# A change to a kernel

A Trainium2 kernel in raw Bass. Each change is traced through the code before it is run; then its result is given, and at the end why.

## The inputs

From the reference program:

~~~python
kernel_name = 'mk_lm_tower_d1_tok_ids512_r4_e1dd5a'
~~~

The reference program's inputs, by name, type and shape:

~~~text
x: int32 [16, 256]
L0_tok_pos_table: float32 [512, 128]
L0_tok_nest_table: float32 [16, 128]
L0_tok_seg_table: float32 [8, 128]
L0_tok_W: float32 [384, 128]
L0_attn_w_qkv: float32 [1536, 128]
L0_attn_w_out: float32 [128, 512]
L0_attn_b_out: float32 [128]
L0_attn_proj: float32 [64, 64]
L0_ffn_Wg: float32 [128, 8]
L0_ffn_bg: float32 [8]
L0_ffn_W1: float32 [8, 128, 512]
L0_ffn_b1: float32 [8, 512]
L0_ffn_W2: float32 [8, 512, 128]
L0_ffn_b2: float32 [8, 128]
~~~

## The kernel

This version passes the check below. Parts that the changes do not touch are left out, as marked.

~~~python
from contextlib import ExitStack
import concourse.bass as bass
from concourse import mybir
class Steps:
    def __init__(self, eng, sem):
        self.eng, self.sem, self.base, self.count = eng, sem, 0, 0
    def done(self, instruction):
        self.add(instruction)
        self.wait()
    def add(self, instruction):
        instruction.then_inc(self.sem, 1)
        self.count += 1
    def wait(self):
        self.eng.wait_ge(self.sem, self.base + self.count)
def span(start, size):
    return slice(start, start + size) if isinstance(start, int) else bass.ds(start, size)
def wait(eng, sem, count):
    if not isinstance(count, int) or count > 0:
        eng.wait_ge(sem, count)
def lm_tower_kernel(nc, x, pos_table, nest_table, seg_table, tok_w, w_qkv, w_out, b_out, proj,
                    w_gate, b_gate, w_one, b_one, w_two, b_two, out):
    f32 = mybir.dt.float32
    f32r = mybir.dt.float32r
    bf16 = mybir.dt.bfloat16
    i32 = mybir.dt.int32
    u32 = mybir.dt.uint32
    ALU = mybir.AluOpType
    ACT = mybir.ActivationFunctionType
    AX = mybir.AxisListType
    B, S = x.shape
    P = 128
    D = tok_w.shape[1]
    SEQS = B
    TILES = B * S // P
    HEADS, DH = 8, 64
    HC = HEADS // 2
    HD = HEADS * DH
    NNEST, NSEG = nest_table.shape[0], seg_table.shape[0]
    E = w_gate.shape[1]
    E_BITS = (E - 1).bit_length()
    FF = w_one.shape[2]
    FC = FF // P
    TOP = 2
    LN_EPS, D_EPS, TOP_EPS = 1e-5, 1e-4, 0.01
    SLOT = 32
    PARTS = 3
    TR = SLOT * PARTS
    CHOICES = TOP * B * S
    CAP = B * S + P
    FTILES = CHOICES // P + E
    EMPTY = E * CAP
    EMPTIES = FTILES - CHOICES // P
    SLOTS = EMPTY + EMPTIES * P
    ROW = D + 2 * E
    PLACES = CHOICES + E * P + EMPTIES * P
    L0, L1 = 4, SEQS - 2
    LAST = (SEQS - 2, SEQS - 1)
    RING = 6
    DIGITS = RING + 3
    LOW_DIGITS = 24 // E_BITS
    def live(n, count=SEQS):
        return not isinstance(n, int) or 0 <= n < count
    def sequences(eng, step, body, per=None):
# ... lines 64 to 78 left out
        def load(group):
            if groups is None:
                return [None] * DIGITS
            word = eng.value_load(groups[0:1, span(group, 1)], min_val=0, max_val=E ** DIGITS - 1)
            return [eng.snap((word >> (E_BITS * k)) & (E - 1)) for k in range(DIGITS)]
# ... lines 84 to 102 left out
    with ctx:
        def sb(name, shape, dt=f32):
            return ctx.enter_context(nc.sbuf_tensor(name, shape, dt))
        def pb(name, shape):
            return ctx.enter_context(nc.psum_tensor(name, shape, f32))
        def sem(name):
            return ctx.enter_context(nc.semaphore(name))
        ident = sb("ident", [P, P])
        before = sb("before", [P, P], bf16)
# ... lines 112 to 155 left out
        qkv_lo = sb("qkv_lo", [P, 3, HD], f32r)
        tokens = sb("tokens", [B, S], i32)
        zeros = sb("zeros", [B, S])
        delta = sb("delta", [B, S])
# ... lines 160 to 162 left out
        nesting = sb("nesting", [B, S], bf16)
        seg_count = sb("seg_count", [B, S], i32)
        seg_int = sb("seg_int", [B, S], i32)
        segments = sb("segments", [B, S], bf16)
        row_of = sb("row_of", [TR, B * S], bf16)
# ... lines 168 to 172 left out
        xhat = sb("xhat", [P, 2, 2, D])
        xT_hi = sb("xT_hi", [P, 2, S], f32r)
        xT_lo = sb("xT_lo", [P, 2, S], f32r)
        qk_max = sb("qk_max", [P, 2, HEADS])
        q_prime = sb("q_prime", [P, 2, HD])
        k_prime = sb("k_prime", [P, 2, HD])
        v_ones = sb("v_ones", [P, 2, HEADS, DH + 1])
        context = sb("context", [P, 2, HC, 2, DH + 1])
        qT = sb("qT", [P, 2, HC, P])
        d_sum = sb("d_sum", [P, HEADS])
        d_inv = sb("d_inv", [P, HEADS])
        heads_out = sb("heads_out", [P, 2, HD])
        oT = sb("oT", [P, 2, HC, P])
        h = sb("h", [P, TILES, D])
        stats2 = sb("stats2", [P, 2, 6])
        moments2 = sb("moments2", [P, 2, 2, 2])
        rstd2 = sb("rstd2", [P, 2, 2])
        shift2 = sb("shift2", [P, 2, 2])
        rows = sb("rows", [P, 2, 2, ROW])
        x2T = sb("x2T", [P, 2, S])
        logits = sb("logits", [P, 2, E])
        top = sb("top", [P, 2, E])
        top_id = sb("top_id", [P, 2, E], u32)
        below = sb("below", [P, 2, E])
        exps = sb("exps", [P, 2, E])
        chosen = sb("chosen", [P, 2, TOP, E])
        chosen_w = sb("chosen_w", [P, 2, TOP, E])
        chosen_at = sb("chosen_at", [P, 2, TOP, E])
        mask = sb("mask", [P, 2, E], bf16)
        last_denom = sb("last_denom", [P, 2])
        last_weight = sb("last_weight", [P, 2, TOP])
        last_chosen_w = sb("last_chosen_w", [P, 2, TOP, E])
        partial = sb("partial", [P, 2, E])
        denom = sb("denom", [P, 2])
        second_at = sb("second_at", [P, 2, E])
        weight = sb("weight", [P, 2, TOP])
        next_row = sb("next_row", [P, E])
        row_at = sb("row_at", [P, 2, E])
        row_id = sb("row_id", [P, 2, 2, TOP], i32)
        rows_used = sb("rows_used", [P, E])
        rows_up = sb("rows_up", [P, E], i32)
        tiles_of = sb("tiles_of", [P, E], i32)
        tiles_to = sb("tiles_to", [P, E])
        shift_at = sb("shift_at", [P, E + 1])
        shift_by = sb("shift_by", [P, E])
        past = qT[:, :, :, :].rearrange("p a c t -> p (a c t)")[:, 0:FTILES * E].rearrange("p (n e) -> p n e", e=E)
        past_by = oT[:, :, :, :].rearrange("p a c t -> p (a c t)")[:, 0:FTILES * E].rearrange("p (n e) -> p n e", e=E)
        expert_f = sb("expert_f", [P, FTILES])
        first_f = sb("first_f", [P, FTILES])
        tile_expert = sb("tile_expert", [P, FTILES + 2 * RING])
        digit = sb("digit", [P, RING])
        digits = sb("digits", [P, FTILES // RING, RING])
        low_word = sb("low_word", [P, FTILES // RING], i32)
        high_digit = sb("high_digit", [P, FTILES // RING], i32)
        group_f = sb("group_f", [P, FTILES // RING])
        group_experts = sb("group_experts", [P, FTILES // RING], i32)
        tile_row = sb("tile_row", [P, FTILES], i32)
        pad_at = sb("pad_at", [P, E], i32)
        spent = qkv_rows[:, :, :].rearrange("p a c -> p (a c)")
        slot_rows = spent[:, 0:RING * ROW].rearrange("p (a r) -> p a r", a=RING)
        y = heads_out[:, :, :].rearrange("p a c -> p (a c)")[:, 0:RING * D].rearrange("p (a d) -> p a d", a=RING)
        sT_hi = sb("sT_hi", [P, 2, P], f32r)
        sT_lo = sb("sT_lo", [P, 2, P], f32r)
        hidden = q_prime[:, :, :]
        hT = k_prime[:, :, :].rearrange("p a (c t) -> p a c t", c=FC)
        y_biased = spent[:, RING * ROW:RING * ROW + 2 * D].rearrange("p (a d) -> p a d", a=2)
        slot_w = sb("slot_w", [P, RING, 1])
        place = sb("place", [P, RING, 1], i32)
        Y_TILES = 8
        y_first = w1_all[:, :, :].rearrange("p e (t d) -> p (e t) d", d=D)
        y_second = b1_all[:, :].rearrange("p (t d) -> p t d", d=D)
        ps_q = pb("ps_q", [P, HD])
        ps_k = pb("ps_k", [P, HD])
        ps_vc = pb("ps_vc", [P, HD])
        ps_qT = pb("ps_qT", [P, HD])
        ps_out = pb("ps_out", [P, 2, HD])
        ps_oy = pb("ps_oy", [P, HD])
        ps_ln = pb("ps_ln", [P, HD])
        ps_ctx = ps_vc[:, 0:HC * (DH + 1)].rearrange("p (c d) -> p c d", c=HC)
        ps_slot, ps_up, ps_hT, ps_y = ps_ln, (ps_q, ps_k), ps_qT, (ps_oy, ps_vc)
        ids_dram = nc.dram_tensor("ids_dram", [2, B, S], bf16)
        slots_dram = nc.dram_tensor("slots_dram", [SLOTS, ROW], f32)
        y_dram = nc.dram_tensor("y_dram", [PLACES, D], f32)
# ... lines 256 to 265 left out
        s_vec = sem("vector_chain")
# ... lines 267 to 290 left out
        s_y, s_h2 = sem("y_done"), sem("h2_ready")
        s_mom2, s_rstd2 = sem("moments2_ready"), sem("rstd2_ready")
        s_xhat2 = sem("xhat2_ready")
        s_x2T, s_x2Tr = sem("x2T_done"), sem("x2T_ready")
        s_lg, s_lgr = sem("logits_done"), sem("logits_read")
        s_below, s_exps = sem("logits_below_top"), sem("gate_exps_ready")
        s_mask = sem("mask_ready")
        s_rank, s_rankr = sem("ranks_done"), sem("ranks_read")
        s_id = sem("row_ids_ready")
        s_weighed, s_last_weighed = sem("weights_ready"), sem("last_weights_ready")
        s_slots = [sem(f"rows_in_slots{a}") for a in range(2)]
        s_w1h, s_w1l = sem("w1_hi_ready"), sem("w1_lo_ready")
        s_empty = sem("empty_rows_in_slots")
# ... lines 304 to 309 left out
        s_up, s_hid = sem("up_done"), sem("hidden_ready")
        s_hT, s_hTr = sem("hidden_T_done"), sem("hidden_T_ready")
        s_down, s_yb = sem("down_done"), sem("y_biased_ready")
        s_meta, s_yr = sem("slot_weights_ready"), sem("y_ready")
        s_placed = [sem(f"y_in_dram{a}") for a in range(RING)]
        s_back = [sem(f"y_in{c}") for c in range(TILES // Y_TILES)]
        s_tot = sem("total_ready")
        s_out = sem("out_written")
        block = ctx.enter_context(nc.Block())
        EMB_DMAS, ATT_DMAS, FFN_DMAS, GATE_DMAS = 8, 4, 3, 2
        def pad(eng, half):
            eng.wait_ge(s_pad_at, 1)
            for e in range(half, E, 2):
                at = eng.value_load(pad_at[0:1, e:e + 1], min_val=0, max_val=EMPTY - P)
                eng.dma_start(slots_dram[bass.ds(at, P), :], pad_rows[:, e, :]).then_inc(s_pad, 16)
        def weighed(eng, p):
            if isinstance(p, int) and p in LAST:
                eng.wait_ge(s_last_weighed, p - LAST[0] + 1)
            else:
                wait(eng, s_weighed, p + 1)
        @block.sync
        def _(sp):
            sp.dma_start(tokens[:, :], x[:, :]).then_inc(s_tok, 16)
            sp.dma_start(tok_rows[:, :, :], tok_w.rearrange("(a p) h -> p a h", p=P)).then_inc(s_emb_w, 16)
            sp.dma_start(pos_rows[:, :, :], pos_table[0:S, :].rearrange("(a p) h -> p a h", p=P)).then_inc(s_emb_w, 16)
            sp.wait_ge(s_zero, 1)
            for r in range(PARTS):
                sp.dma_start(nest_rows[SLOT * r:SLOT * r + NNEST, :], nest_table[:, :]).then_inc(s_emb_w, 16)
                sp.dma_start(seg_rows[SLOT * r + NNEST:SLOT * r + NNEST + NSEG, :], seg_table[:, :])\
                    .then_inc(s_emb_w, 16)
            for r in range(2):
# ... lines 341 to 360 left out
            sp.wait_ge(s_const, 1)
            sp.dma_start(slots_dram[EMPTY:SLOTS, :].rearrange("(n p) r -> p n r", p=P), empty_rows[:, :, :])\
                .then_inc(s_empty, 16)
            pad(sp, 0)
# ... lines 365 to 367 left out
            for a in range(2):
                sp.wait_ge(s_slots[a], 16 * 2 * TOP * SEQS // 2)
            def load_slots(n, at):
                sp.dma_start(slot_rows[:, n % RING, :], slots_dram[bass.ds(at, P), :]).then_inc(s_slot[n % RING], 16)
            for n in range(RING):
                load_slots(n, sp.value_load(tile_row[0:1, n:n + 1], min_val=0, max_val=SLOTS - P))
            def load_ahead(n, a, i, before, after):
                if live(n, FTILES) and live(n + RING, FTILES):
                    sp.wait_ge(s_meta, n + 1)
                    at = sp.value_load(tile_row[0:1, span(n + RING, 1)], min_val=0, max_val=SLOTS - P)
                    sp.dma_start(slot_rows[:, a, :], slots_dram[bass.ds(at, P), :]).then_inc(s_slot[a], 16)
            slot_tiles(sp, load_ahead)
            for a in range(RING):
# ... lines 381 to 388 left out
        def _(pool):
# ... lines 390 to 414 left out
            for r in range(RING):
                nc.gpsimd.memset(digit[:, r:r + 1], float(E ** r))
            step.done(nc.gpsimd.memset(before[:, :], 1.0))
            nc.gpsimd.affine_select(out=before[:, :], in_=before[:, :], compare_op=ALU.is_gt, fill=0.0, base=0,
# ... lines 419 to 430 left out
            step.done(nc.gpsimd.memset(empty_rows[:, :, :], 0.0))
            nc.gpsimd.iota(pad_rows[:, :, D + E:ROW], [[P, E], [0, E]], base=CHOICES, channel_multiplier=1,
                           allow_small_or_imprecise_dtypes=True)
            nc.gpsimd.iota(empty_rows[:, :, D + E:ROW], [[P, EMPTIES], [0, E]], base=CHOICES + E * P,
                           channel_multiplier=1, allow_small_or_imprecise_dtypes=True).then_inc(s_const, 1)
            def take_wait():
                step.wait()
                step.add(nc.gpsimd.tensor_tensor(spare[:, :], minus_half[:, :], ln_eps[:, :], ALU.add))
            def scale_and_shift(p, a, mom, rs, sh, mom_sem, out_sem):
                pool.wait_ge(mom_sem, p + 1)
                step.done(nc.gpsimd.tensor_tensor(rs[:, a, :], mom[:, a, :, 1], ln_eps[:, :], ALU.add))
                step.done(nc.gpsimd.tensor_tensor(rs[:, a, :], rs[:, a, :], minus_half[:, :], ALU.pow))
                step.done(nc.gpsimd.tensor_tensor(sh[:, a, :], mom[:, a, :, 0], rs[:, a, :], ALU.mult))
                nc.gpsimd.tensor_tensor(sh[:, a, :], zero[:, :], sh[:, a, :], ALU.subtract).then_inc(out_sem, 1)
            def weigh(p, a):
                pool.wait_ge(s_exps, p + 1)
                terms, width = exps, E // 2
                while width:
                    step.done(nc.gpsimd.tensor_tensor(partial[:, :, 0:width], terms[:, :, 0:width],
                                                      terms[:, :, width:2 * width], ALU.add))
                    terms, width = partial, width // 2
                step.done(nc.gpsimd.tensor_tensor(denom[:, :], partial[:, :, 0], top_eps[:, :], ALU.mult))
                step.done(nc.gpsimd.tensor_tensor(denom[:, :], denom[:, :], exps[:, :, 1], ALU.add))
                step.done(nc.gpsimd.tensor_tensor(denom[:, :], denom[:, :], one[:, :], ALU.add))
                step.done(nc.gpsimd.tensor_tensor(weight[:, :, 0], denom[:, :], minus_one[:, :], ALU.pow))
                pool.wait_ge(s_mask, p + 1)
                step.add(nc.gpsimd.tensor_tensor(second_at[:, :, :], chosen[:, :, 1, :],
                                                 second[:, None, :].to_broadcast([P, 2, E]), ALU.mult))
                step.done(nc.gpsimd.tensor_tensor(weight[:, :, 1], weight[:, :, 0], exps[:, :, 1], ALU.mult))
                nc.gpsimd.tensor_tensor(rows[:, a, :, D + E:ROW], second_at[:, :, :],
                                        token_id[:, span(2 * p, 2), None].to_broadcast([P, 2, E]), ALU.add)
                step.done(nc.gpsimd.tensor_tensor(chosen_w[:, :, :, :], chosen[:, :, :, :],
                                                  weight[:, :, :, None].to_broadcast([P, 2, TOP, E]), ALU.mult))
                nc.gpsimd.tensor_tensor(rows[:, a, :, D:D + E], chosen_w[:, :, 0, :], chosen_w[:, :, 1, :],
                                        ALU.add).then_inc(s_weighed, 1)
            def scatter(p, a):
                pool.wait_ge(s_id, p + 1)
                take_wait()
                for j in range(2):
                    for k in range(TOP):
                        nc.gpsimd.indirect_dma_start(
                            slots_dram[:, :], bass.IndirectOffsetOnAxis(row_id[:, a, j, k:k + 1], 0),
                            rows[:, a, j, :], None).then_inc(s_slots[a], 16)
            def sequence(p, a, half):
                if live(p - 3):
                    if isinstance(p, int) and p - 3 in LAST:
                        pool.wait_ge(s_last_weighed, p - 3 - LAST[0] + 1)
                    else:
                        weigh(p - 3, 1 - a)
                        if isinstance(p, int) and p == SEQS:
                            scale_and_shift(p - 1, 1 - a, moments2, rstd2, shift2, s_mom2, s_rstd2)
                        pool.wait_ge(s_weighed, p - 2)
                    scatter(p - 3, 1 - a)
                if live(p + 2):
                    scale_and_shift(p + 2, a, moments, rstd, shift, s_mom, s_rstd)
                if live(p - 1) and not (isinstance(p, int) and p == SEQS):
                    scale_and_shift(p - 1, 1 - a, moments2, rstd2, shift2, s_mom2, s_rstd2)
                if live(p):
                    pool.wait_ge(s_w1h, p + 1)
                    at = span(p * (E * FF // SEQS), E * FF // SEQS)
                    nc.gpsimd.tensor_tensor(w1_lo[:, at], w1_all[:, :, :].rearrange("p e f -> p (e f)")[:, at],
                                            w1_hi[:, at].bitcast(f32), ALU.subtract).then_inc(s_w1l, 1)
            sequences(pool, step, sequence, 34)
            def place_y(n, a, i, before, after):
                if live(n, FTILES):
                    pool.wait_ge(s_yr, n + 1)
                    take_wait()
                    nc.gpsimd.indirect_dma_start(
                        y_dram[:, :], bass.IndirectOffsetOnAxis(place[:, a, :], 0),
                        y[:, a, :], None).then_inc(s_placed[a], 16)
            slot_tiles(pool, place_y, step, RING)
        @block.scalar
        def _(act):
# ... lines 504 to 519 left out
            def xT_high(p, a):
                act.wait_ge(s_xT, p + 1)
                wait(act, s_v, 2 * p - 2)
                nc.scalar.activation(xT_hi[:, a, :], ps_ln[:, 0:S], ACT.Copy).then_inc(s_xh, 1)
            def q_exp(t, a):
                act.wait_ge(s_qs, t + 1)
                nc.scalar.activation(q_prime[:, a, :], q_prime[:, a, :], ACT.Exp).then_inc(s_qp, 1)
            def k_exp(t, a):
                act.wait_ge(s_ks, t + 1)
                nc.scalar.activation(k_prime[:, a, :], k_prime[:, a, :], ACT.Exp).then_inc(s_kp, 1)
            def v_copy(t, a):
                act.wait_ge(s_v, t + 1)
                wait(act, s_c, t - 1)
                nc.scalar.activation(v_ones[:, a, :, 0:DH], ps_vc[:, :].rearrange("p (h d) -> p h d", h=HEADS),
                                     ACT.Copy).then_inc(s_vo, 1)
            def qT_copy(t, a):
                act.wait_ge(s_qT, t + 1)
                wait(act, s_o, t - 1)
                nc.scalar.activation(qT[:, a, :, :], ps_qT[:, :], ACT.Copy).then_inc(s_qTr, 1)
            def context_copy(t, a):
                act.wait_ge(s_c, t + 1)
                nc.scalar.activation(context[0:DH, a, :, 0, :], ps_ctx[0:DH], ACT.Copy)
                nc.scalar.activation(context[DH:P, a, :, 1, :], ps_ctx[DH:P], ACT.Copy).then_inc(s_cr, 1)
            def oT_copy(t, a):
                act.wait_ge(s_oT, t + 1)
                nc.scalar.activation(oT[:, a, :, :], ps_oy[:, :], ACT.Copy).then_inc(s_oTr, 1)
            def x2T_copy(p, a):
                act.wait_ge(s_x2T, p + 1)
                nc.scalar.activation(x2T[:, a, :], ps_ln[:, 0:S], ACT.Copy).then_inc(s_x2Tr, 1)
            def w1_high(p):
                at = span(p * (E * FF // SEQS), E * FF // SEQS)
                nc.scalar.activation(w1_hi[:, at], w1_all[:, :, :].rearrange("p e f -> p (e f)")[:, at],
                                     ACT.Copy).then_inc(s_w1h, 1)
            def normalize(p, a, rs, sh, dst, rstd_sem, out_sem):
                act.wait_ge(rstd_sem, p + 1)
                for k in range(2):
                    last = nc.scalar.activation(dst(k), h[:, span(2 * p + k, 1), :].rearrange("p o d -> p (o d)"),
                                                ACT.Identity, bias=sh[:, a, k:k + 1], scale=rs[:, a, k:k + 1])
                last.then_inc(out_sem, 1)
            def sequence(p, a, half):
                for j in range(2):
                    t = 2 * p + j
                    if j == 1 and live(p - 2):
                        x2T_copy(p - 2, a)
                    if live(p):
                        context_copy(t, j)
                    if live(t - 1, TILES):
                        oT_copy(t - 1, 1 - j)
                    if live(t + 1, TILES):
                        q_exp(t + 1, 1 - j)
                    if j == 0 and live(p + 1):
                        xT_high(p + 1, 1 - a)
                    if live(t + 1, TILES):
                        k_exp(t + 1, 1 - j)
                    if j == 0 and live(p - 2):
                        wait(act, s_slots[a], 16 * 2 * TOP * (half - 1))
                        normalize(p - 2, a, rstd2, shift2, lambda k: rows[:, a, k, 0:D], s_rstd2, s_xhat2)
                    if live(t + 1, TILES):
                        v_copy(t + 1, 1 - j)
                    if live(t + 1, TILES):
                        qT_copy(t + 1, 1 - j)
                    if j == 1 and live(p - 2):
                        act.wait_ge(s_below, p - 1)
                        weighed(act, p - 3)
                        nc.scalar.activation(exps[:, :, :], below[:, :, :], ACT.Exp).then_inc(s_exps, 1)
                    if j == 1 and live(p + 2):
                        wait(act, s_xT, p + 1)
                        normalize(p + 2, a, rstd, shift, lambda k: xhat[:, a, k, :], s_rstd, s_xhat)
                    if j == 1 and live(p):
                        w1_high(p)
            act.wait_ge(s_ctx0, 3)
            act.wait_ge(s_w1, 16)
# ... lines 592 to 594 left out
            def slot_tile(n, a, i, before, after):
# ... lines 596 to 599 left out
                if live(n - 2, FTILES):
                    b = (a - 2) % RING
                    act.wait_ge(s_yb, n - 1)
                    if live(n - 2 - RING, FTILES):
                        act.wait_ge(s_placed[b], 16 * (i if b == a - 2 else i - 1))
                    nc.scalar.activation(y[:, b, :], y_biased[:, b % 2, :], ACT.Copy,
                                         scale=slot_w[:, b, :]).then_inc(s_yr, 1)
                if live(n + 3, FTILES):
                    act.wait_ge(s_sT, n + 4)
                    wait(act, s_up, n + 2)
                    nc.scalar.activation(sT_hi[:, (a + 1) % 2, :], ps_slot[:, 0:P], ACT.Copy).then_inc(s_sh, 1)
            slot_tiles(act, slot_tile)
            for c in range(TILES // Y_TILES):
# ... lines 613 to 618 left out
        def _(dve):
# ... lines 620 to 638 left out
            step.done(nc.vector.tensor_scalar(seg_int[:, :], seg_count[:, :], NSEG - 1, None, ALU.bitwise_and))
            nc.vector.tensor_scalar(segments[:, :], seg_int[:, :], float(NNEST), None, ALU.add).then_inc(s_ids, 1)
            dve.wait_ge(s_wT, 1)
            step.done(nc.vector.tensor_copy(pos_part[:, :, :], ps_oy[:, 0:2 * D].rearrange("p (a d) -> p a d", a=2)))
# ... lines 643 to 661 left out
            def hot(p, a):
                wait(dve, s_emb, p - 1)
                nc.vector.tensor_scalar(one_hot[:, a, :], row_of[:, span(p * S, S)], table_id[:, 0:1], None,
                                        ALU.is_equal).then_inc(s_hot, 1)
            def stats_of(p, st):
                for j in range(2):
                    last = nc.vector.bn_stats(st[:, j, :], h[:, span(2 * p + j, 1), :].rearrange("p o d -> p (o d)"))
                step.add(last)
            def moments_of(a, st, mom, out_sem):
                for j in range(2):
                    last = nc.vector.bn_aggr(mom[:, a, j, :], st[:, j, :])
                last.then_inc(out_sem, 1)
            def embed(p, a):
                dve.wait_ge(s_emb, p + 1)
                nc.vector.tensor_tensor(h[:, span(2 * p, 2), :], ps_ln[:, 0:S].rearrange("p (a d) -> p a d", a=2),
                                        pos_part[:, :, :], ALU.add).then_inc(s_h, 1)
            def xT_low(p, a):
                dve.wait_ge(s_xh, p + 1)
                nc.vector.tensor_tensor(xT_lo[:, a, :], ps_ln[:, 0:S], xT_hi[:, a, :].bitcast(f32),
                                        ALU.subtract).then_inc(s_xl, 1)
            def head_max(t, ps, n, done_sem):
                dve.wait_ge(done_sem, t + 1)
                step.add(nc.vector.tensor_reduce(qk_max[:, n, :], ps[:, :].rearrange("p (h f) -> p h f", h=HEADS),
                                                 AX.X, ALU.max))
            def subtract_max(t, a, ps, dst, n, free_sem, out_sem):
                wait(dve, free_sem, t - 1)
                nc.vector.tensor_tensor(dst[:, a, :].rearrange("p (h f) -> p h f", h=HEADS),
                                        ps[:, :].rearrange("p (h f) -> p h f", h=HEADS),
                                        qk_max[:, n, :, None].to_broadcast([P, HEADS, DH]),
                                        ALU.subtract).then_inc(out_sem, 1)
            heads = ps_out[:, :, 0:HC * (DH + 1)].rearrange("p r (c d) -> p r c d", c=HC)
            def divisor(t):
                dve.wait_ge(s_o, t + 1)
                step.add(nc.vector.tensor_scalar(d_sum[:, :].rearrange("p (r c) -> p r c", r=2), heads[:, :, :, DH],
                                                 D_EPS, None, ALU.add))
            def invert():
                step.add(nc.vector.reciprocal(d_inv[:, :], d_sum[:, :]))
            def divide(t, a):
                nc.vector.tensor_tensor(
                    heads_out[:, a, :].rearrange("p (r c d) -> p r c d", r=2, c=HC), heads[:, :, :, 0:DH],
                    d_inv[:, :].rearrange("p (r c) -> p r c", r=2)[:, :, :, None].to_broadcast([P, 2, HC, DH]),
                    ALU.mult).then_inc(s_or, 1)
            def residual(t):
                dve.wait_ge(s_y, t + 1)
                at = h[:, span(t, 1), :].rearrange("p o d -> p (o d)")
                nc.vector.tensor_tensor(at, ps_oy[:, 0:D], at, ALU.add).then_inc(s_h2, 1)
            def read_logits(p):
                dve.wait_ge(s_lg, p + 1)
                nc.vector.tensor_tensor(logits[:, :, :], ps_ln[:, 0:2 * E].rearrange("p (j e) -> p j e", j=2),
                                        gate_b[:, None, :].to_broadcast([P, 2, E]), ALU.add).then_inc(s_lgr, 1)
            def find_top():
                for j in range(2):
                    last = nc.vector.max(top[:, j, :], logits[:, j, :])
                step.add(last)
            def find_top_ids():
                for j in range(2):
                    last = nc.vector.max_index(top_id[:, j, :], top[:, j, :], logits[:, j, :])
                step.add(last)
            def below_top():
                nc.vector.tensor_tensor(below[:, :, :], top[:, :, :], top[:, :, 0:1].to_broadcast([P, 2, E]),
                                        ALU.subtract).then_inc(s_below, 1)
            def choose(p):
                weighed(dve, p - 1)
                step.done(nc.vector.tensor_tensor(
                    chosen[:, :, :, :], expert_id[:, None, None, :].to_broadcast([P, 2, TOP, E]),
                    top_id[:, :, 0:TOP, None].to_broadcast([P, 2, TOP, E]), ALU.is_equal))
                nc.vector.tensor_tensor(mask[:, :, :], chosen[:, :, 0, :], chosen[:, :, 1, :], ALU.add)\
                    .then_inc(s_mask, 1)
            def read_ranks(p):
                dve.wait_ge(s_rank, p + 1)
                step.add(nc.vector.tensor_tensor(row_at[:, :, :], ps_ln[:, 0:2 * E].rearrange("p (j e) -> p j e", j=2),
                                                 next_row[:, None, :].to_broadcast([P, 2, E]), ALU.add))
            def move_next_row():
                nc.vector.tensor_tensor(next_row[:, :], ps_ln[:, 2 * E:3 * E], next_row[:, :], ALU.add)\
                    .then_inc(s_rankr, 1)
            def rows_of_choices():
                step.add(nc.vector.tensor_tensor(chosen_at[:, :, :, :], chosen[:, :, :, :],
                                                 row_at[:, :, None, :].to_broadcast([P, 2, TOP, E]), ALU.mult))
            def give_rows(a):
                nc.vector.tensor_reduce(row_id[:, a, :, :], chosen_at[:, :, :, :], AX.X, ALU.max).then_inc(s_id, 1)
            def even(p, a):
                t = 2 * p
                more = live(t + 1, TILES)
                ranks = live(p - 3)
                if live(t - 2, TILES):
                    residual(t - 2)
                if more:
                    head_max(t + 1, ps_q, 0, s_q)
                if ranks:
                    read_ranks(p - 3)
                if more or ranks:
                    step.wait()
                if more:
                    subtract_max(t + 1, 1, ps_q, q_prime, 0, s_qT, s_qs)
                if ranks:
                    move_next_row()
                    rows_of_choices()
                if more:
                    head_max(t + 1, ps_k, 1, s_k)
                if more or ranks:
                    step.wait()
                if more:
                    subtract_max(t + 1, 1, ps_k, k_prime, 1, s_c, s_ks)
                if ranks:
                    give_rows(1 - a)
                if live(p):
                    divisor(t)
                if live(p + 1):
                    xT_low(p + 1, 1 - a)
                if live(p):
                    step.wait()
                    invert()
                if live(p + 2):
                    hot(p + 2, a)
                if live(p):
                    step.wait()
                    divide(t, 0)
            def odd(p, a):
                t = 2 * p + 1
                more = live(t + 1, TILES)
# ... lines 782 to 821 left out
                    below_top()
                if live(p) or live(p - 2):
                    step.wait()
                if live(p):
                    divide(t, 1)
                if live(p - 2):
                    choose(p - 2)
            def weigh_last(p, a):
                dve.wait_ge(s_exps, p + 1)
                step.done(nc.vector.tensor_reduce(last_denom[:, :], exps[:, :, :], AX.X, ALU.add))
                step.done(nc.vector.scalar_tensor_tensor(last_denom[:, :], last_denom[:, :], TOP_EPS, exps[:, :, 1],
                                                         ALU.mult, ALU.add))
                step.done(nc.vector.tensor_scalar(last_denom[:, :], last_denom[:, :], 1.0, None, ALU.add))
                step.done(nc.vector.reciprocal(last_weight[:, :, 0], last_denom[:, :]))
                step.done(nc.vector.tensor_tensor(last_weight[:, :, 1], last_weight[:, :, 0], exps[:, :, 1], ALU.mult))
                nc.vector.scalar_tensor_tensor(rows[:, a, :, D + E:ROW], chosen[:, :, 1, :], float(B * S),
                                               token_id[:, 2 * p:2 * p + 2, None].to_broadcast([P, 2, E]),
                                               ALU.mult, ALU.add)
                step.done(nc.vector.tensor_tensor(last_chosen_w[:, :, :, :], chosen[:, :, :, :],
                                                  last_weight[:, :, :, None].to_broadcast([P, 2, TOP, E]), ALU.mult))
                nc.vector.tensor_tensor(rows[:, a, :, D:D + E], last_chosen_w[:, :, 0, :], last_chosen_w[:, :, 1, :],
                                        ALU.add).then_inc(s_last_weighed, 1)
            def sequence(p, a, half):
                even(p, a)
                odd(p, a)
                if isinstance(p, int) and p - 2 in LAST:
                    weigh_last(p - 2, a)
            dve.wait_ge(s_row, 16 * 2 * PARTS)
            dve.wait_ge(s_gate_w, 16 * GATE_DMAS)
            dve.wait_ge(s_const, 1)
            sequences(dve, step, sequence, 30)
            nc.vector.tensor_copy(pad_at[:, :], next_row[:, :]).then_inc(s_pad_at, 1)
            step.done(nc.vector.tensor_tensor(rows_used[:, :], next_row[:, :], expert_at[:, 0:E], ALU.subtract))
            step.done(nc.vector.tensor_scalar(rows_up[:, :], rows_used[:, :], float(P - 1), None, ALU.add))
            step.done(nc.vector.tensor_scalar(tiles_of[:, :], rows_up[:, :], P.bit_length() - 1, None,
                                              ALU.logical_shift_right))
            step.add(nc.vector.memset(tile_expert[:, :], 0.0))
            step.done(nc.vector.memset(shift_at[:, :], 0.0))
            step.done(nc.vector.tensor_tensor_scan(tiles_to[:, :], tiles_of[:, :], shift_at[:, 0:E], 0.0, ALU.add, ALU.add))
            step.done(nc.vector.scalar_tensor_tensor(shift_at[:, 1:E + 1], tiles_to[:, :], -float(P), expert_at[:, 1:E + 1],
                                                     ALU.mult, ALU.add))
            step.done(nc.vector.tensor_tensor(shift_by[:, :], shift_at[:, 1:E + 1], shift_at[:, 0:E], ALU.subtract))
            step.done(nc.vector.tensor_tensor(past[:, :, :], tiles_to[:, None, :].to_broadcast([P, FTILES, E]),
                                              tile_id[:, :, None].to_broadcast([P, FTILES, E]), ALU.is_le))
            step.add(nc.vector.tensor_reduce(expert_f[:, :], past[:, :, :], AX.X, ALU.add))
            step.done(nc.vector.tensor_tensor(past_by[:, :, :], past[:, :, :],
                                              shift_by[:, None, :].to_broadcast([P, FTILES, E]), ALU.mult))
            step.done(nc.vector.tensor_reduce(first_f[:, :], past_by[:, :, :], AX.X, ALU.add))
            nc.vector.scalar_tensor_tensor(tile_row[:, :], tile_id[:, :], float(P), first_f[:, :], ALU.mult, ALU.add)
            nc.vector.tensor_scalar(tile_expert[:, 1:FTILES + 1], expert_f[:, :], float(E - 1), None, ALU.min)\
                .then_inc(s_tiles, 1)
            dve.wait_ge(s_tiles, 1)
            def expert_of(d):
                return tile_expert[:, :].rearrange("p (g r) -> p g r", r=RING)\
                    [:, d // RING:d // RING + FTILES // RING, d % RING]
            step.add(nc.vector.tensor_copy(high_digit[:, :], expert_of(DIGITS - 1)))
            step.done(nc.vector.tensor_tensor(
                digits[:, :, :], tile_expert[:, 0:FTILES].rearrange("p (g r) -> p g r", r=RING),
                digit[:, None, :].to_broadcast([P, FTILES // RING, RING]), ALU.mult))
            step.done(nc.vector.tensor_reduce(group_f[:, :], digits[:, :, :], AX.X, ALU.add))
            for d in range(RING, LOW_DIGITS):
                step.done(nc.vector.scalar_tensor_tensor(low_word[:, :] if d == LOW_DIGITS - 1 else group_f[:, :],
                                                         expert_of(d), float(E ** d), group_f[:, :], ALU.mult, ALU.add))
            nc.vector.scalar_tensor_tensor(group_experts[:, :], high_digit[:, :], E_BITS * LOW_DIGITS, low_word[:, :],
                                           ALU.logical_shift_left, ALU.bitwise_or).then_inc(s_groups, 1)
            dve.wait_ge(s_groups, 1)
            dve.wait_ge(s_ffn_w, 16 * (E + 2))
            def slot_tile(n, a, i, before, after):
                if live(n + 3, FTILES):
                    dve.wait_ge(s_sh, n + 4)
                    nc.vector.tensor_tensor(sT_lo[:, (a + 1) % 2, :], ps_slot[:, 0:P],
                                            sT_hi[:, (a + 1) % 2, :].bitcast(f32), ALU.subtract).then_inc(s_sl, 1)
                if live(n + 2, FTILES):
                    dve.wait_ge(s_up, n + 3)
# ... lines 896 to 898 left out
                if live(n + 2, FTILES):
                    b = (a + 2) % RING
                    if live(n + 2 - RING, FTILES):
                        dve.wait_ge(s_placed[b], 16 * (i if b == a + 2 else i + 1))
                    nc.vector.tensor_copy(slot_w[:, b, :], slot_rows[:, b, bass.ds(after + D, 1)])
                    nc.vector.tensor_copy(place[:, b, :], slot_rows[:, b, bass.ds(after + (D + E), 1)])\
                        .then_inc(s_meta, 1)
                if live(n - 1, FTILES):
                    dve.wait_ge(s_down, n)
                    wait(dve, s_yr, n - 2)
                    nc.vector.tensor_tensor(y_biased[:, (a - 1) % 2, :], ps_y[(a - 1) % 2][:, 0:D],
                                            b2_all[:, bass.ds(before * D, D)], ALU.add).then_inc(s_yb, 1)
            slot_tiles(dve, slot_tile, groups=group_experts)
            for c in range(TILES // Y_TILES):
                at = slice(c * Y_TILES, c * Y_TILES + Y_TILES)
                dve.wait_ge(s_back[c], 16 * TOP)
                step.done(nc.vector.tensor_tensor(y_first[:, at, :], y_first[:, at, :], y_second[:, at, :], ALU.add))
                nc.vector.tensor_tensor(y_first[:, at, :], y_first[:, at, :], h[:, at, :], ALU.add).then_inc(s_tot, 1)
        @block.tensor
        def _(pe):
# ... lines 919 to 925 left out
            pe.wait_ge(s_att_w, 16 * ATT_DMAS)
            nc.tensor.transpose(ps_k[:, 0:P], proj_diag[:, :], idn).then_inc(s_t1, 1)
            for c in range(HC):
                last = nc.tensor.transpose(ps_qT[:, c * P:c * P + P], out_rows[:, c * P:c * P + P], idn)
# ... lines 930 to 951 left out
            def embed(p, a):
                pe.wait_ge(s_hot, p + 1)
                wait(pe, s_x2Tr, p - 3)
                for j in range(2):
                    last = nc.tensor.matmul(ps_ln[:, j * D:j * D + D], one_hot[:, a, j * P:j * P + P], table[:, 0, :],
                                            start=True, stop=True)
                last.then_inc(s_emb, 1)
            def x_transpose(p, a):
                pe.wait_ge(s_xhat, p + 1)
                if live(p - 4):
                    pe.wait_ge(s_rankr, p - 3)
                else:
                    pe.wait_ge(s_h, p + 1)
                for j in range(2):
                    last = nc.tensor.transpose(ps_ln[:, j * P:j * P + P], xhat[:, a, j, :], idn)
                last.then_inc(s_xT, 1)
            def product(n, ps, a, j, out_sem):
                for m, (w, xt) in enumerate(((qkv_hi, xT_hi), (qkv_lo, xT_hi), (qkv_hi, xT_lo))):
                    last = nc.tensor.matmul(ps[:, :], xt[:, a, j * P:j * P + P], w[:, n, :], start=(m == 0), stop=(m == 2))
                last.then_inc(out_sem, 1)
            def q_product(t, p, a, j):
                pe.wait_ge(s_xl, p + 1)
                wait(pe, s_qs, t)
                product(0, ps_q, a, j, s_q)
            def k_product(t, a, j):
                wait(pe, s_ks, t)
                product(1, ps_k, a, j, s_k)
            def v_product(t, a, j):
                wait(pe, s_cr, t)
                product(2, ps_vc, a, j, s_v)
            def q_transpose(t, a):
                pe.wait_ge(s_qp, t + 1)
                wait(pe, s_qTr, t)
                for c in range(HC):
                    last = nc.tensor.transpose(ps_qT[:, c * P:c * P + P], q_prime[:, a, c * P:c * P + P], idn)
                last.then_inc(s_qT, 1)
            def context_product(t, a):
                pe.wait_ge(s_kp, t + 1)
                pe.wait_ge(s_vo, t + 1)
                for n in range(HEADS):
                    r = DH * (n % 2)
                    last = nc.tensor.matmul(ps_ctx[r:r + DH, n // 2, :], k_prime[:, a, n * DH:n * DH + DH],
                                            v_ones[:, a, n, :], start=True, stop=True)
                last.then_inc(s_c, 1)
            def out_product(t, a):
                pe.wait_ge(s_cr, t + 1)
                pe.wait_ge(s_qTr, t + 1)
                wait(pe, s_or, t)
                for c in range(HC):
                    at = c % 2 * 2 * (DH + 1)
                    last = nc.tensor.matmul(ps_out[:, c // 2, at:at + 2 * (DH + 1)], qT[:, a, c, :],
                                            context[:, a, c, :, :].rearrange("p r d -> p (r d)"), start=True, stop=True)
                last.then_inc(s_o, 1)
            def o_transpose(t, a):
                pe.wait_ge(s_or, t + 1)
                wait(pe, s_h2, t)
                for c in range(HC):
                    last = nc.tensor.transpose(ps_oy[:, c * P:c * P + P], heads_out[:, a, c * P:c * P + P], idn)
                last.then_inc(s_oT, 1)
            def y_product(t, a):
                pe.wait_ge(s_oTr, t + 1)
                nc.tensor.matmul(ps_oy[:, 0:D], part_ones[:, :], table[:, 1, :], start=True, stop=False)
                for c in range(HC):
                    last = nc.tensor.matmul(ps_oy[:, 0:D], oT[:, a, c, :], out_w[:, c, :], start=False, stop=(c == HC - 1))
                last.then_inc(s_y, 1)
            def x2_transpose(p, a):
                pe.wait_ge(s_xhat2, p + 1)
                if live(p + 3):
                    pe.wait_ge(s_xl, p + 4)
                else:
                    pe.wait_ge(s_rankr, p)
                for j in range(2):
                    last = nc.tensor.transpose(ps_ln[:, j * P:j * P + P], rows[:, a, j, 0:D], idn)
                last.then_inc(s_x2T, 1)
            def gate_product(p, a):
                pe.wait_ge(s_x2Tr, p + 1)
                if live(p + 4):
                    pe.wait_ge(s_h, p + 5)
                for j in range(2):
                    last = nc.tensor.matmul(ps_ln[:, j * E:j * E + E], x2T[:, a, j * P:j * P + P], gate_w[:, :],
                                            start=True, stop=True)
                last.then_inc(s_lg, 1)
            def rank_product(p):
                pe.wait_ge(s_mask, p + 1)
                nc.tensor.matmul(ps_ln[:, 0:E], before[:, :], mask[:, 0, :], start=True, stop=True)
                nc.tensor.matmul(ps_ln[:, E:2 * E], before[:, :], mask[:, 1, :], start=True, stop=False)
                nc.tensor.matmul(ps_ln[:, E:2 * E], ones[:, :], mask[:, 0, :], start=False, stop=True)
                nc.tensor.matmul(ps_ln[:, 2 * E:3 * E], ones[:, :], mask[:, 0, :], start=True, stop=False)
                nc.tensor.matmul(ps_ln[:, 2 * E:3 * E], ones[:, :], mask[:, 1, :], start=False, stop=True)\
                    .then_inc(s_rank, 1)
            def sequence(p, a, half):
                for j in range(2):
                    t = 2 * p + j
                    np_, na, nj = (p, a, 1) if j == 0 else (p + 1, 1 - a, 0)
                    more = live(t + 1, TILES)
                    if more:
                        q_product(t + 1, np_, na, nj)
                    if j == 1 and live(p + 2):
                        embed(p + 2, a)
                    if live(p):
                        context_product(t, j)
                    if j == 0 and live(p - 3):
                        rank_product(p - 3)
                    if live(t - 1, TILES):
                        o_transpose(t - 1, 1 - j)
                    if more:
                        k_product(t + 1, na, nj)
                    if j == 1 and live(p - 2):
                        gate_product(p - 2, a)
                    if live(p):
                        out_product(t, j)
                    if j == 0 and live(p + 1):
                        x_transpose(p + 1, 1 - a)
                    if more:
                        v_product(t + 1, na, nj)
                        q_transpose(t + 1, 1 - j)
                    if live(t - 1, TILES):
                        y_product(t - 1, 1 - j)
                    if j == 0 and live(p - 2):
                        x2_transpose(p - 2, a)
            sequences(pe, None, sequence)
            pe.wait_ge(s_groups, 1)
            pe.wait_ge(s_w1l, SEQS)
            pe.wait_ge(s_ffn_w, 16 * (E + 2))
            def slot_tile(n, a, i, before, after):
# ... lines 1077 to 1089 left out
                if live(n + 3, FTILES):
                    b = (a + 3) % RING
                    pe.wait_ge(s_slot[b], 16 * (i + 1 if b == a + 3 else i + 2))
                    wait(pe, s_sl, n + 3)
                    nc.tensor.transpose(ps_slot[:, 0:P], slot_rows[:, b, 0:D], idn).then_inc(s_sT, 1)
                if live(n - 1, FTILES):
                    b = (a - 1) % 2
# ... lines 1097 to 1105 left out
_INS = ['x', 'L0_tok_pos_table', 'L0_tok_nest_table', 'L0_tok_seg_table', 'L0_tok_W', 'L0_attn_w_qkv',
        'L0_attn_w_out', 'L0_attn_b_out', 'L0_attn_proj', 'L0_ffn_Wg', 'L0_ffn_bg', 'L0_ffn_W1', 'L0_ffn_b1',
        'L0_ffn_W2', 'L0_ffn_b2']
_OUT = (16, 256, 128)
def kernel(**inputs):
# ... lines 1111 to 1116 left out
    for name in _INS:
        a = _np.ascontiguousarray(inputs[name])
        arrays[f"in_{name}"] = a
        args.append(nc.dram_tensor(f"in_{name}", a.shape, _mybir.dt.from_np(a.dtype), kind="ExternalInput").ap())
    args.append(nc.dram_tensor("out", _OUT, _mybir.dt.float32, kind="ExternalOutput").ap())
# ... lines 1122 to 1125 left out
~~~

## The check

Each version is built for the chip and then run in the instruction-level simulator with its race detector on. The run must end, and the outputs must be finite and agree with the reference within bounds. A version can fail by a data race, a semaphore race, a deadlock, NaN or inf, wrong values, a read of memory that it has not written, or a refusal by the build. The simulator fills memory that was never written with NaN and refuses most reads of bytes that still belong to an earlier tile. The race detector takes semaphore waits and drains, with what follows from them, as order. Queue order serves between TensorE's matmuls and transposes, except in the row-tile case below; on another engine it does not order a compute instruction's write after an earlier compute instruction's read, whatever the distance. It also counts as data races, when nothing orders them, two engines on one PSUM bank and 32-partition quadrant, reads included; two matmuls from different row tiles of one tiling mode into one bank and quadrant; and two Pool instructions in which different Q7 cores both read or both write the same 16 partitions, the cores being counted from each operand's start partition. A wait on an engine's compute instruction covers its earlier compute instructions. Most reads of SBUF or PSUM bytes last written under another tensor's name are refused, padding included.

## Change 1, to the kernel above

~~~diff
--- before.py
+++ after.py
@@ -188,7 +188,7 @@
         moments2 = sb("moments2", [P, 2, 2, 2])
         rstd2 = sb("rstd2", [P, 2, 2])
         shift2 = sb("shift2", [P, 2, 2])
-        rows = sb("rows", [P, 2, 2, ROW])
+        rows = sb("rows", [P, 3, 2, ROW])
         x2T = sb("x2T", [P, 2, S])
         logits = sb("logits", [P, 2, E])
         top = sb("top", [P, 2, E])
@@ -231,8 +231,7 @@
         spent = qkv_rows[:, :, :].rearrange("p a c -> p (a c)")
         slot_rows = spent[:, 0:RING * ROW].rearrange("p (a r) -> p a r", a=RING)
         y = heads_out[:, :, :].rearrange("p a c -> p (a c)")[:, 0:RING * D].rearrange("p (a d) -> p a d", a=RING)
-        sT_hi = sb("sT_hi", [P, 2, P], f32r)
-        sT_lo = sb("sT_lo", [P, 2, P], f32r)
+        sT_hi, sT_lo = xT_hi[:, :, 0:P], xT_lo[:, :, 0:P]
         hidden = q_prime[:, :, :]
         hT = k_prime[:, :, :].rearrange("p a (c t) -> p a c t", c=FC)
         y_biased = spent[:, RING * ROW:RING * ROW + 2 * D].rearrange("p (a d) -> p a d", a=2)
@@ -322,6 +321,8 @@
             for e in range(half, E, 2):
                 at = eng.value_load(pad_at[0:1, e:e + 1], min_val=0, max_val=EMPTY - P)
                 eng.dma_start(slots_dram[bass.ds(at, P), :], pad_rows[:, e, :]).then_inc(s_pad, 16)
+        def place_of(p, a):
+            return 2 if isinstance(p, int) and p == SEQS - 1 else a
         def weighed(eng, p):
             if isinstance(p, int) and p in LAST:
                 eng.wait_ge(s_last_weighed, p - LAST[0] + 1)
@@ -457,11 +458,11 @@
                 step.add(nc.gpsimd.tensor_tensor(second_at[:, :, :], chosen[:, :, 1, :],
                                                  second[:, None, :].to_broadcast([P, 2, E]), ALU.mult))
                 step.done(nc.gpsimd.tensor_tensor(weight[:, :, 1], weight[:, :, 0], exps[:, :, 1], ALU.mult))
-                nc.gpsimd.tensor_tensor(rows[:, a, :, D + E:ROW], second_at[:, :, :],
+                nc.gpsimd.tensor_tensor(rows[:, place_of(p, a), :, D + E:ROW], second_at[:, :, :],
                                         token_id[:, span(2 * p, 2), None].to_broadcast([P, 2, E]), ALU.add)
                 step.done(nc.gpsimd.tensor_tensor(chosen_w[:, :, :, :], chosen[:, :, :, :],
                                                   weight[:, :, :, None].to_broadcast([P, 2, TOP, E]), ALU.mult))
-                nc.gpsimd.tensor_tensor(rows[:, a, :, D:D + E], chosen_w[:, :, 0, :], chosen_w[:, :, 1, :],
+                nc.gpsimd.tensor_tensor(rows[:, place_of(p, a), :, D:D + E], chosen_w[:, :, 0, :], chosen_w[:, :, 1, :],
                                         ALU.add).then_inc(s_weighed, 1)
             def scatter(p, a):
                 pool.wait_ge(s_id, p + 1)
@@ -470,7 +471,7 @@
                     for k in range(TOP):
                         nc.gpsimd.indirect_dma_start(
                             slots_dram[:, :], bass.IndirectOffsetOnAxis(row_id[:, a, j, k:k + 1], 0),
-                            rows[:, a, j, :], None).then_inc(s_slots[a], 16)
+                            rows[:, place_of(p, a), j, :], None).then_inc(s_slots[a], 16)
             def sequence(p, a, half):
                 if live(p - 3):
                     if isinstance(p, int) and p - 3 in LAST:
@@ -572,8 +573,9 @@
                     if live(t + 1, TILES):
                         k_exp(t + 1, 1 - j)
                     if j == 0 and live(p - 2):
-                        wait(act, s_slots[a], 16 * 2 * TOP * (half - 1))
-                        normalize(p - 2, a, rstd2, shift2, lambda k: rows[:, a, k, 0:D], s_rstd2, s_xhat2)
+                        if place_of(p - 2, a) == a:
+                            wait(act, s_slots[a], 16 * 2 * TOP * (half - 1))
+                        normalize(p - 2, a, rstd2, shift2, lambda k: rows[:, place_of(p - 2, a), k, 0:D], s_rstd2, s_xhat2)
                     if live(t + 1, TILES):
                         v_copy(t + 1, 1 - j)
                     if live(t + 1, TILES):
@@ -834,12 +836,12 @@
                 step.done(nc.vector.tensor_scalar(last_denom[:, :], last_denom[:, :], 1.0, None, ALU.add))
                 step.done(nc.vector.reciprocal(last_weight[:, :, 0], last_denom[:, :]))
                 step.done(nc.vector.tensor_tensor(last_weight[:, :, 1], last_weight[:, :, 0], exps[:, :, 1], ALU.mult))
-                nc.vector.scalar_tensor_tensor(rows[:, a, :, D + E:ROW], chosen[:, :, 1, :], float(B * S),
+                nc.vector.scalar_tensor_tensor(rows[:, place_of(p, a), :, D + E:ROW], chosen[:, :, 1, :], float(B * S),
                                                token_id[:, 2 * p:2 * p + 2, None].to_broadcast([P, 2, E]),
                                                ALU.mult, ALU.add)
                 step.done(nc.vector.tensor_tensor(last_chosen_w[:, :, :, :], chosen[:, :, :, :],
                                                   last_weight[:, :, :, None].to_broadcast([P, 2, TOP, E]), ALU.mult))
-                nc.vector.tensor_tensor(rows[:, a, :, D:D + E], last_chosen_w[:, :, 0, :], last_chosen_w[:, :, 1, :],
+                nc.vector.tensor_tensor(rows[:, place_of(p, a), :, D:D + E], last_chosen_w[:, :, 0, :], last_chosen_w[:, :, 1, :],
                                         ALU.add).then_inc(s_last_weighed, 1)
             def sequence(p, a, half):
                 even(p, a)
@@ -1021,7 +1023,7 @@
                 else:
                     pe.wait_ge(s_rankr, p)
                 for j in range(2):
-                    last = nc.tensor.transpose(ps_ln[:, j * P:j * P + P], rows[:, a, j, 0:D], idn)
+                    last = nc.tensor.transpose(ps_ln[:, j * P:j * P + P], rows[:, place_of(p, a), j, 0:D], idn)
                 last.then_inc(s_x2T, 1)
             def gate_product(p, a):
                 pe.wait_ge(s_x2Tr, p + 1)
~~~

### Trace

1. Hunks in order.
 - `rows` becomes `[P, 3, 2, ROW]`: a third place.
 - `sT_hi`, `sT_lo` stop being tensors and become views `xT_hi[:, :, 0:P]`, `xT_lo[:, :, 0:P]`.
 - New helper `place_of(p, a)`: 2 when `p` is the int `SEQS - 1`, otherwise `a`.
 - Pool `weigh`: both writes to `rows` go through `place_of`.
 - Pool `scatter`: the DMA source uses `place_of`; `row_id[:, a, j, k:k + 1]` and `s_slots[a]` keep `a`.
 - ACT `normalize` of p - 2: destination through `place_of`, and the wait on `s_slots[a]` is skipped when the place is 2.
 - DVE `weigh_last`: both writes to `rows` through `place_of`.
 - PE `x2_transpose`: the read of `rows` through `place_of`.

2. Space. `max_index` fills `top_id` of width E beside `exps` of the same width. With E = 8, ROW = 128 + 16 = 144, and the third place adds 2 * 144 * 4 = 1152 bytes per partition. The two removed tensors free 2 * 2 * 128 * 4 = 2048 bytes. The footprint shrinks.

3. Is the view legal where it is used? `xT_hi[:, :, 0:P]` keeps dim 0 as the partitions, with a step of S = 256 over the two halves. `sT_hi[:, (a + 1) % 2, :]` is then 128 contiguous f32r elements, and `.bitcast(f32)` keeps the element size. The writer is still ACT for hi and DVE for lo, under the name the reader uses. Legal.

4. Can an ACT write to `sT_hi` in the slot phase overtake a late read of `xT_hi`? The last readers are the PE products for tile 31 and DVE's `xT_low(15)`. ACT writes only after `act.wait_ge(s_sT, n + 4)`, so the first write needs `s_sT` >= 1. That increment comes from the PE transpose issued after the whole of `sequences(pe, None, sequence)`, so a wait on it covers the products. `q_product` had waited on `s_xl`, so the DVE read is covered too.

 For `sT_lo`, DVE waits `s_sh >= n + 4`, which follows `s_sT`. The PE lines reading both views inside `slot_tile` are left out, but the two-way rotation is unaltered. This aliasing closes.

5. Do all users of sequence 15 agree on place 2? Take the tail, where p is an int.
 - Step p = 17, a = 1: ACT `normalize(15)` writes `rows[:, 2, k, 0:D]`; PE `x2_transpose(15, 1)` reads place 2; DVE `weigh_last(15, 1)` writes columns D to ROW of place 2.
 - Step p = 18, a = 0: Pool `scatter(15, 1)` sends `rows[:, 2, j, :]`.

 All 144 columns are written before the DMA, which follows `s_last_weighed` >= 2. Inside the loop p is not an int, so the place is `a`. The body of `sequences` is left out, but L1 = SEQS - 2 = 14 and the tests `isinstance(p, int) and p == SEQS` show that the tail is unrolled. No mismatch of places.

6. What did the skipped wait hold? At p = 17, with half = 8, it was `s_slots[1]` >= 16 * 2 * 2 * 7 = 448. Each scatter gives 4 DMAs of 16 = 64, and the odd sequences 1, 3, ..., 13 are seven scatters. So it waited until scatter 13 had finished completely. For `rows` the reason is gone: sequence 15 no longer writes place 1.

7. Did scatter 13 read anything else that sequence 15 overwrites? Its DMAs also read `row_id[:, 1, j, k:k + 1]`. `row_id` is still `[P, 2, 2, TOP]`. At p = 18 DVE runs `give_rows(1 - a)` with a = 0, so `nc.vector.tensor_reduce(row_id[:, 1, :, :], ...)` overwrites the same bytes for sequence 15. The printed `give_rows` has no wait on `s_slots`.

8. How was that order kept in earlier sequences? Take sequence 7 at p = 9: ACT waits `s_slots[1]` for sequences 1, 3 and 5, then increments `s_xhat2`; PE `x2_transpose`, ACT `x2T_copy`, PE `gate_product`, DVE `read_logits`, `choose`, PE `rank_product` and DVE `read_ranks` follow in a chain of waits to `give_rows(7)`. So the wait in `normalize` carried the `row_id` order as well. For sequence 14 at p = 16 it is still there: `s_slots[0]` >= 448, covering scatter 12. Only sequence 15 has lost it.

9. Could another path order `give_rows(15)` after scatter 13? Candidates:
 - `s_slots[0]` at p = 16 covers even sequences up to 12, issued before scatter 13.
 - `s_rstd2` >= 16, which `normalize(15)` needs: at p = 16 Pool runs `weigh(13)`, then `scale_and_shift(p - 1, ...)` for sequence 15, and only then `scatter(13)`. The increment precedes the scatter.
 - `s_weighed` >= 14 is raised by `weigh(13)`, also before the scatter. Sequences 14 and 15 use `s_last_weighed`, raised by DVE itself.
 - `s_exps`, `s_below`, `s_mask`, `s_rank` and `s_rankr` come from ACT, DVE and PE.
 - `w1_lo` and its `s_w1l` stop at p = 15, before the scatter, and are awaited by PE only after its sequences.
 - `sp.wait_ge(s_slots[a], 16 * 2 * TOP * SEQS // 2)` is on SP, far later, and frees nothing for this DVE write.

 No path remains. It fails even if the offsets are read by the Pool core while it generates descriptors: no Pool instruction at or after scatter 13 is awaited before `give_rows(15)`. The Trainium skill says that engines run independently unless a semaphore joins them, and that DMA completion is known only from the full semaphore count.

10. Left out: part of `odd` (lines 782 to 821). It precedes `give_rows(15)` on DVE; nothing printed suggests a wait on `s_slots` there, and the verdict rests on the printed chain.

11. Other places. `chosen` and `exps` use waits that are untouched. Semaphore counts are the same, since only a wait was removed, so no new hang appears. `place_of` is defined before the engine blocks that call it.

12. Weighing. The aliased `sT` views and the third place close. The missing order between scatter 13's read of `row_id[:, 1]` and the DVE write by `give_rows(15)` holds on every schedule and should be reported by the race detector before any output is compared. Stale or new row numbers could also give wrong values, but later. The forecast is a data race on `row_id`.

Verdict before the run: it fails with a data race (chance of passing: 6 in 100).

### Result

The version failed with a data race.

~~~text
RaceCondition: Single-core race (core 0)
WRITE(row_id) without proper synchronization with prior op READ(row_id) that updates rows_in_slots1 to 400, but this WRITE only waited on rows_in_slots1 >= 384.
Prior Instruction I-1028 :  PL DMACopy out=[dt.float32@slots_dram_set:[[144, 34816], [1, 144]]] in=[dt.float32@rows_set+288:[[864, 128], [1, 144]], dt.int32@row_id_set+4:[[8, 128], [1, 1]], R[Pool_last_index_1026]] queue=qPoolDynamic mode=Copy oob_is_err=True cce_op=AluOpType.bypass single_packet=False ant_dge_precooked=False  update:S[rows_in_slots1]+=16
Current Instruction I-2813 : DVE TensorReduce wait:S[vector_chain]>=274 out=[dt.int32@row_id_set+4:[[8, 128], [1, 4]]] in=[dt.float32@chosen_at_set:[[32, 128], [8, 4], [1, 8]]] op=AluOpType.max axis=AxisListType.X  update:S[row_ids_ready]++1
Prior Instruction Traceback:
  File 
~~~

## Trying a fix

Step 7 names this fault. Scatter 13's first DMA raises `rows_in_slots1` from 384 to 400; `give_rows(15)` writes `row_id_set+4` with only 384 counted, the wait of `normalize(13)`. A third `row_id` place supplies separation without restoring the removed wait.

~~~diff
--- before.py
+++ after.py
@@ -209,5 +209,5 @@
         next_row = sb("next_row", [P, E])
         row_at = sb("row_at", [P, 2, E])
-        row_id = sb("row_id", [P, 2, 2, TOP], i32)
+        row_id = sb("row_id", [P, 3, 2, TOP], i32)
         rows_used = sb("rows_used", [P, E])
         rows_up = sb("rows_up", [P, E], i32)
@@ -471,5 +471,5 @@
                     for k in range(TOP):
                         nc.gpsimd.indirect_dma_start(
-                            slots_dram[:, :], bass.IndirectOffsetOnAxis(row_id[:, a, j, k:k + 1], 0),
+                            slots_dram[:, :], bass.IndirectOffsetOnAxis(row_id[:, place_of(p, a), j, k:k + 1], 0),
                             rows[:, place_of(p, a), j, :], None).then_inc(s_slots[a], 16)
             def sequence(p, a, half):
@@ -766,5 +766,5 @@
                     subtract_max(t + 1, 1, ps_k, k_prime, 1, s_c, s_ks)
                 if ranks:
-                    give_rows(1 - a)
+                    give_rows(place_of(p - 3, 1 - a))
                 if live(p):
                     divisor(t)
~~~

`give_rows(15)` writes place 2 of `row_id`, which no earlier scatter reads, and `scatter(15)` reads that place after `s_id` >= 16. Sequence 14 keeps its wait of 448 on `s_slots[0]`. Semaphore counts do not change. The 16 added bytes per partition fit in the 896 that the change saved. The remaining risk is a fault in the `sT` views, whose PE readers are left out; their printed waits close, so passing is likely. Chance of passing: 89 in 100.

The patched version passed the check.

The run confirms that a third `row_id` place removes the race and shows no second fault in the simulator; the patched version was not run on a chip. The patch cures the fault by separation and adds no wait. It gives up 16 bytes per partition and no part of the change. The three hunks passed together, so none is proven alone. The left-out PE readers of the `sT` views passed as well. No other printed place needs mending.

## Why change 1 failed

The rule comes from the check: a write after a read on another queue needs order from semaphore waits or drains, with what follows from them, or bytes of its own. Before the change, the 448 awaited by `normalize` for sequence 15 reached `give_rows` through the chain from `s_xhat2`, so a wait placed for `rows` guarded `row_id` too.

A chip could be harmed: the Trainium skill says engines run unsynchronised without a semaphore, so a late scatter 13 could take sequence 15's row numbers. How often is not known.

The trace in hindsight. The forecast before the first run was right. Steps 6 to 9 decided it, and they hold. Recounted: 64 per scatter, seven odd scatters to 13, 1152 bytes added and 2048 freed. Step 10 rested on left-out lines of `odd`; the failing run settles that they hold no wait that orders this pair. The patched version keeps the `sT_hi` and `sT_lo` views, so step 4 stands in the simulator.

To carry over. When a change gives one buffer an extra place and drops a semaphore wait for it, list every other operand the waited DMAs read or write, such as the offset table of an indirect DMA, and check that the next conflicting access to the same bytes is still ordered.
